# A change to a kernel

A Trainium2 kernel in raw Bass. Each change is traced through the code before it is run; then its result is given, and at the end why.

## The inputs

From the reference program:

~~~python
kernel_name = 'mk_sandwich_d2_jaxref_r8_cc9c5e'
~~~

The reference program's inputs, by name, type and shape:

~~~text
L0_attn_x: float32 [4, 1024, 128]
L0_attn_qkv_w: float32 [128, 384]
L0_attn_qkv_b: float32 [384]
L0_attn_out_w: float32 [128, 128]
L0_attn_out_b: float32 [128]
L0_attn_g_attn: float32 [128]
L0_attn_b_attn: float32 [128]
L0_attn_g1: float32 [128]
L0_attn_b1: float32 [128]
L0_attn_g2: float32 [128]
L0_attn_b2: float32 [128]
L0_attn_w_ctx: float32 [128, 128]
L0_attn_w_x: float32 [128, 128]
L0_attn_b_inl: float32 [128]
L0_attn_ff_w1: float32 [128, 512]
L0_attn_ff_b1: float32 [512]
L0_attn_ff_w2: float32 [512, 128]
L0_attn_ff_b2: float32 [128]
L0_ffn_Wg: float32 [128, 8]
L0_ffn_bg: float32 [8]
L0_ffn_W1: float32 [8, 128, 512]
L0_ffn_b1: float32 [8, 512]
L0_ffn_W2: float32 [8, 512, 128]
L0_ffn_b2: float32 [8, 128]
L1_attn_norm_w: float32 [128]
L1_attn_norm_b: float32 [128]
L1_attn_in_proj_w: float32 [128, 512]
L1_attn_conv_w: float32 [256, 4]
L1_attn_conv_b: float32 [256]
L1_attn_x_proj_w: float32 [256, 96]
L1_attn_dt_proj_w: float32 [64, 256]
L1_attn_dt_proj_b: float32 [256]
L1_attn_A_log: float32 [256, 16]
L1_attn_D_param: float32 [256]
L1_attn_out_proj_w: float32 [256, 128]
L1_ffn_g_info: float32 [12, 2, 128]
L1_ffn_W_qkv: float32 [128, 384]
L1_ffn_W_proj: float32 [128, 128]
L1_ffn_b_proj: float32 [128]
~~~

## The kernel

This version passes the check below. Parts that the changes do not touch are left out, as marked.

~~~python
from contextlib import ExitStack
import concourse.bass as bass
from concourse import mybir
F32 = mybir.dt.float32
BF16 = mybir.dt.bfloat16
I32 = mybir.dt.int32
ALU = mybir.AluOpType
ACT = mybir.ActivationFunctionType
AX = mybir.AxisListType
P = 128
B, S, D = 4, 1024, 128
CH = 512
H, HD = 16, 8
SCALE = float(HD) ** -0.5
GH = 4
GROUPS = B * H // GH
# ... lines 17 to 24 left out
QT = S // P
REG = 5
XQ = 32
FF = 512
E = 8
# ... lines 30 to 36 left out
                  ("moe_b2", E), ("norm_w", 1), ("norm_b", 1), ("conv_w", CI * KC), ("conv_b", CI), ("dt_b", CI),
                  ("A_log", CI * DS), ("D_param", CI), ("q_gate", 1), ("proj_b", 1), ("part12", 1), ("part2", 1),
                  ("mask_mul", 1), ("mask_add", 1), ("mask_reg", 1)):
    COLS[_name] = (sum(n for _, n in COLS.values()), _n)
NCOLS = sum(n for _, n in COLS.values())
def build(nc, a, out):
# ... lines 43 to 49 stand in the diff
    dens_o, dens_x = (t.rearrange("b g (j r) n -> b (g j) r n", r=32)[:, :, HD:2 * HD, :] for t in (scratch_o, scratch_x))
    with ExitStack() as ctx:
        def sb(name, shape, dt=F32):
            return ctx.enter_context(nc.sbuf_tensor(name, shape, dt))
        phase_sems = []
        def sem(name):
# ... lines 56 to 61 left out
        x_res = sb("x_res", [P, B * S])
        h0 = sb("h0", [P, B * S])
        v_tok = sb("v_tok", [P, B * QT * D])
# ... lines 65 to 67 left out
        for name, shape, dt in (
                ("cols", [P, NCOLS], F32), ("qkv_w", [P, 3 * D], F32), ("v_bias", [P, CH], F32),
                ("out_w", [P, D], F32), ("w_ctx", [P, D], F32), ("w_x", [P, D], F32),
                ("ff_w1", [P, FF], F32), ("ff_w2", [P, FF // P, D], F32), ("Wg", [P, E], F32), ("bg", [P, CH // P * E], F32),
                ("W1", [P, E, FF], F32), ("W2", [P, E, FF // P, D], F32), ("in_proj_w", [P, 2 * DI], F32),
                ("x_proj_dt", [P, CI, DR], F32), ("x_proj_bc", [P, CI, 3 * 2 * DS], F32), ("dt_proj_w", [DR, DI], F32),
                ("out_proj_w", [P, CI, D], F32), ("qkv2_w", [P, 3 * D], F32), ("proj_w", [P, D], F32),
                ("ident", [P, P], F32), ("mean_w", [P, P], F32), ("centre_w", [P, P], F32),
                ("head_sel", [P, H], F32), ("head_back", [H, P], F32), ("sim_sum", [H, P], F32), ("iota", [P, CH // P, E], F32),
# ... lines 77 to 86 left out
        bc_parts = sb("bc_parts", [6 * DS, S], BF16)
# ... lines 88 to 93 left out
        work = sb("work", [P, NWK, S])
        ps = ctx.enter_context(nc.psum_tensor("ps", [P, 8, CH], F32))
# ... lines 96 to 111 left out
        CONV = work[:, 17:20, :].rearrange("p a n -> p (a n)")[:, 0:CI * (KC - 1 + S)].rearrange("p (i n) -> p i n", i=CI)
        def norm_sems(tag):
            return {k: sem(f"{tag}_{k}") for k in ("centred", "squared", "var", "log", "rstd", "out", "affine")}
        pair = (SQ, RSTD, [bank(c, 0) for c in range(2)], [bank(c, 3) for c in range(2)])
        def norm_pe(pe, s, n, src, ready, tiles=pair):
            sq, _, centred, var = tiles
            for c in range(len(sq)):
                ready(pe, c)
                nc.tensor.matmul(centred[c], w["centre_w"][:, :], src[c], start=True, stop=True).then_inc(s["centred"], 1)
# ... lines 121 to 123 left out
        def norm_act(act, s, n, twice=False, both=None, tiles=pair):
            sq, rstd, centred, var = tiles
            for c in range(len(rstd)):
                act.wait_ge(s["centred"], n + c)
                nc.scalar.activation(sq[c], centred[c], ACT.Square).then_inc(s["squared"], 1)
            for c in range(len(rstd)):
# ... lines 130 to 136 left out
                nc.scalar.activation(rstd[c], var[c], ACT.Ln, bias=bias, scale=scale).then_inc(s["log"], 1)
                act.wait_ge(s["log"], n + c)
                nc.scalar.activation(rstd[c], rstd[c], ACT.Exp, scale=-0.5).then_inc(s["rstd"], 1)
        def norm_dve(dve, s, n, dst, gain=None, shift=None, tiles=pair):
            _, rstd, centred, _ = tiles
            for c in range(len(rstd)):
                dve.wait_ge(s["rstd"], n + c)
                nc.vector.tensor_tensor(dst[c], centred[c], rstd[c], ALU.mult).then_inc(s["out"], 1)
                if gain:
                    dve.wait_ge(s["out"], n + c)
                    nc.vector.tensor_scalar(dst[c], dst[c], col(gain), col(shift), ALU.mult,
                                            ALU.add).then_inc(s["affine"], 1)
        def qkv_sems(tag):
            d = {k: sem(f"{tag}_{k}") for k in ("qk", "v", "qk_sb", "part1", "rest", "part2", "part3", "v_kept")}
# ... lines 151 to 161 left out
        def qkv_act(act, s, n, biased, parts):
            for c in range(2):
# ... lines 164 to 169 left out
                nc.scalar.copy(parts[c][:, 0, :, :], QK32[c]).then_inc(s["part1"], 1)
            for c in range(2):
                act.wait_ge(s["rest"], n + c)
                nc.scalar.copy(parts[c][:, 1, :, :], REST[c]).then_inc(s["part2"], 1)
        def qkv_dve(dve, s, n, b, biased, parts):
            for c in range(2):
                dve.wait_ge(s["v"], n + c)
                dst = v_tok[:, bass.ds(b * S, S)].rearrange("p (g k f) -> p g k f", g=H // GH, k=QT)[:, :, 4 * c:4 * c + 4, :]
                src = bank(c, 3).rearrange("p (k g f) -> p g k f", k=4, g=H // GH)
# ... lines 179 to 185 left out
                nc.vector.tensor_tensor(REST[c], QK32[c], parts[c][:, 0, :, :], ALU.subtract).then_inc(s["rest"], 1)
# ... lines 187 to 200 left out
        NB = 3
# ... lines 202 to 207 left out
        EB = [[work[:, 13 + 2 * i + pr, :].rearrange("p (a n) -> p a n", a=2) for pr in range(2)] for i in range(2)]
        EX = work[:, 18, :].rearrange("p (a n) -> p a n", a=2)
        OS = chunks(17)
        SX = work[:, 20, 0:XQ]
        ZEROS = work[:, 19, :]
        SA = [ps[:, i, :] for i in range(3)]
        SB = [ps[:, 3 + 2 * pr:5 + 2 * pr, :] for pr in range(2)]
        OB = ps[:, 7, :]
# ... lines 216 to 220 left out
        def attention(tag, causal):
            NX = 0 if causal else 1
# ... lines 223 to 232 left out
            NU = 2 * NP1
# ... lines 234 to 272 left out
            loaded = [sem(f"{tag}_loaded{p}") for p in range(NB)]
            s_xrows = [sem(f"{tag}_xrows{p}") for p in range(NB)]
            m_rows = [sem(f"{tag}_m_rows{p}") for p in range(NB)]
# ... lines 276 to 282 left out
            def sp_load(sp, gi, p):
                for j in range(GH):
                    r = RT * (j % 2)
                    sp.dma_start(KP[p][r:r + HR, j // 2, :], scratch_k[gi * GH + j, :, :]).then_inc(loaded[p], 16)
                    sp.dma_start(q_cols(p, j, 0, S)[r:r + HR, :], scratch_q[gi * GH + j, :, :]).then_inc(loaded[p], 16)
# ... lines 288 to 295 left out
            def sp_store(sp, gi, o):
# ... lines 297 to 299 left out
                else:
                    q = 1 if o else 0
                    dst = scratch_o.rearrange("b g p n -> (b g) p n")[gi, :, q * CH:(q + 1) * CH]
                    sp.dma_start(dst, OS[q]).then_inc(o_stored[o], 16)
# ... lines 304 to 312 left out
            def pe_max(pe, gi, p, k, i):
                base = gi * (NU + 1)
                if i == 0:
                    pe.wait_ge(loaded[p], k * LOAD)
                if i == NP1:
                    pe.wait_ge(sems["scores1_read"], base + NU - 1)
# ... lines 319 to 322 left out
                if pr == "x":
                    pe.wait_ge(s_xrows[p], 16 * GH)
                    pe.wait_ge(sems["scores1_read"], base + 1 + 2 * i - 1)
# ... lines 326 to 337 left out
                for par in range(2):
                    u = 2 * i + par
                    pe.wait_ge(sems["scores1_read"], base + 1 + max(0, u - 2))
                    rows = slice(RT * par, RT * par + HR)
                    dst = SA[u % 3]
                    mm = nc.tensor.matmul(dst[:, 0:width], q_cols(p, 2 * pr + par, qt * P, P)[rows, :],
                                          KP[p][rows, pr, half * CH:half * CH + width], start=True, stop=not diag)
                if diag:
                    for part in range(2):
                        for par in range(2):
                            dst = SA[(2 * i + par) % 3]
# ... lines 349 to 382 left out
            def pe_values(pe, gi, p, n):
# ... lines 384 to 400 left out
                for j in range(GH):
                    src = EB[slot_at[n]][j // 2][:, j % 2, off:CH]
                    mm = nc.tensor.matmul(OB[32 * j:32 * j + 32, off:CH], VP[p][:, kc, j, :], src,
                                          start=(kc == 0), stop=(kc == lastk[qh]))
                mm.then_inc(sems["pv_done"], 1)
            def pe_step(pe, gi, p, k, ahead):
                def maxima(items):
                    for d, i in items:
                        if d <= ahead:
                            pe_max(pe, gi + d, (p + d) % NB, k + (p + d) // NB, i)
                for n in range(NQ):
# ... lines 412 to 415 left out
                    elif ahead:
                        pe_scores(pe, gi + 1, (p + 1) % NB, k + (p + 1) // NB, n + 2 - NQ)
# ... lines 418 to 435 left out
            def act_copy(act, gi, o):
                act.wait_ge(sems["pv_done"], gi * NQ + ends[o] + 1)
                act.wait_ge(o_stored[o], gi * 16 + 16)
                dst, src = (SX, OB[:, 0:XQ]) if NX and o == 1 else (OS[1 if o else 0], OB)
                nc.scalar.copy(dst, src).then_inc(sems["o_sb"], 1)
            def dve_max(dve, gi, p, i):
# ... lines 442 to 446 left out
                for par in range(2):
                    if pr == "x":
                        dst = m_cat[:, par, 32:33]
                    else:
                        at = QT * (2 * pr + par) + qt
                        dst = m_cat[:, half, at:at + 1]
                    nc.vector.tensor_reduce(dst, SA[(2 * i + par) % 3][:, 0:width], AX.X,
# ... lines 454 to 472 left out
            def dve_step(dve, gi, p, ahead):
                for n in range(NQ):
                    for d, i in plan[2 * n] + plan[2 * n + 1]:
                        if d <= ahead:
                            dve_max(dve, gi + d, (p + d) % NB, i)
            return dict(locals())
        def run_attention(tag, causal, loads=()):
# ... lines 480 to 482 left out
            v_init, s_w2 = sem(f"{tag}_v_init"), sem(f"{tag}_w")
            s_init = [sem(f"{tag}_init{p}") for p in range(NB)]
            s_xrows = t["s_xrows"]
            with nc.Block() as block:
                @block.sync
                def _(sp):
                    for q in range(NO):
                        sp.sem_inc(t["o_stored"][q], 16)
                    for g in range(NB):
# ... lines 492 to 497 left out
                    t["sp_rows"](sp, 0, 0)
                    for name in loads:
                        dst = w[name][tuple(slice(None) for _ in w[name].shape)]
                        sp.dma_start(dst, a[name]).then_inc(s_w2, 16)
                    for g in range(GROUPS):
# ... lines 503 to 514 stand in the diff
                def _(pe):
                    for i in range(NP1 + 1):
                        t["pe_max"](pe, 0, 0, 1, i)
                    for i in range(LEAD):
                        t["pe_max"](pe, 1, 1, 1, i)
                    for n in range(2):
                        t["pe_scores"](pe, 0, 0, 1, n)
                    for g in range(GROUPS):
                        t["pe_step"](pe, g, g % NB, g // NB + 1, ahead[g])
                @block.scalar
                def _(act):
                    act.preload_act_table_set("natural_log_exp_and_others")
                    for g in range(GROUPS):
                        t["act_step"](act, g, g % NB, g > 0)
                    t["act_copy"](act, GROUPS - 1, NO - 1)
                @block.vector
                def _(dve):
# ... lines 532 to 537 left out
                    for g in range(GROUPS):
                        t["dve_step"](dve, g, g % NB, ahead[g])
                def pool_v(pool, gi, p):
                    rows = v_tok[:, bass.ds(gi * (QT * GH * HD), QT * GH * HD)].rearrange(
# ... lines 542 to 544 left out
                def _(pool):
                    for p in range(1, NB):
                        pool.memset(KP[p], 1.0).then_inc(s_init[p], 1)
                    for p in range(NB):
                        pool.memset(VP[p], 0.0).then_inc(v_init, 1)
                        pool.wait_ge(v_init, 2 * p + 1)
# ... lines 551 to 556 stand in the diff
                        pool.wait_ge(sems["pv_done"], (g - NB + 1) * NQ)
                        pool_v(pool, g, g % NB)
        s_w, s_halves, s_zero = sem("s_w"), sem("s_halves"), sem("s_zero")
        s_gate, s_rows0 = [sem(f"s_gate{i}") for i in range(8)], sem("s_rows0")
        zero_tile = work[:, 1, :].bitcast(BF16)[:, 0:S]
        with nc.Block() as block:
            @block.sync
            def _(sp):
                for name in early:
                    dst = w[name][tuple(slice(None) for _ in w[name].shape)]
                    sp.dma_start(dst, a[name]).then_inc(s_w, 16)
                for name, of in halves:
                    for r in (0, RT):
                        src = a[of].rearrange("(h i) n -> i h n", h=2)
                        sp.dma_start(w[name][r:r + RT, :, :], src).then_inc(s_halves, 16)
                sp.wait_ge(s_halves, 16 * 2 * len(halves))
                sp.wait_ge(s_zero, 1)
                for b in range(B):
# ... lines 575 to 577 left out
                sp.wait_ge(s_rows0, 16 * 2 * B)
# ... lines 579 to 627 left out
        with nc.Block() as block:
            @block.sync
            def _(sp):
# ... lines 631 to 633 left out
                def load(b):
                    for c in range(2):
                        sp.wait_ge(a_free, b * 2 + c + 1)
                        sp.dma_start(XIN[c], x_dram[bass.ds(b * QT + 4 * c, 4), :, :].rearrange("t p f -> p t f")
                                     ).then_inc(a_x[c], 16)
                load(0)
                with sp.Fori(0, B // 2 - 1) as i:
                    for s in range(2):
                        b = i * 2 + s
                        load(b + 1)
                        qkv_store(sp, a_qkv, b * 2 + 1, b, a_stored[s], A_PARTS[s])
                load(B - 1)
                for s in range(2):
                    qkv_store(sp, a_qkv, (B - 2 + s) * 2 + 1, B - 2 + s, a_stored[s], A_PARTS[s])
                for s in range(2):
                    for c in range(2):
                        sp.wait_ge(a_stored[s][c], STORED * (B // 2) + 16)
            @block.tensor
            def _(pe):
                pe.sem_inc(a_free, 2)
                with pe.Fori(0, B) as b:
# ... lines 655 to 663 left out
                    def normed(pe, c):
                        pe.wait_ge(a_norm["affine"], b * 2 + c + 1)
                        pe.wait_ge(a_norm["log"], b * 2 + c + 1)
# ... lines 667 to 678 left out
            def _(dve):
                dve.sem_inc(a_centred_read, 1)
                with dve.Fori(0, B // 2) as i:
                    for s in range(2):
# ... lines 683 to 687 left out
                        for c in range(2):
# ... lines 689 to 693 left out
                            dve.wait_ge(a_norm["rstd"], n + c)
# ... lines 695 to 701 left out
            def _(pool):
                with pool.Fori(0, B) as b:
                    for c in range(2):
                        pool.wait_ge(a_copied, b * 2 + c + 1)
                        nc.gpsimd.tensor_copy(x_res[:, bass.ds(b * S + c * CH, CH)], XR[c]).then_inc(a_kept, 1)
# ... lines 707 to 709 left out
        C = 4
# ... lines 711 to 728 left out
        with nc.Block() as block:
            @block.sync
            def _(sp):
                def load(t):
                    for c in range(C):
                        src = heads_o[t * 2 + c // 2, :, :, (c % 2) * CH:(c % 2 + 1) * CH]
                        sp.dma_start(G_OL[c], src).then_inc(g_ol[c], 16)
                        src = dens_o[t * 2 + c // 2, :, :, (c % 2) * CH:(c % 2 + 1) * CH]
                        sp.dma_start(G_DEN[c], src).then_inc(g_ol[c], 16)
# ... lines 738 to 864 left out
                            nc.gpsimd.tensor_tensor(G_CW[c], G_GV[c], FACTOR, ALU.mult).then_inc(cs["scaled"], 1)
                            pool.wait_ge(cs["scaled"], t * (2 * STEPS - 2) + 2 * s + c // 2 + 1)
                            nc.gpsimd.tensor_tensor(G_CW[c], G_CW[c], G_XS[c], ALU.subtract).then_inc(cs["drag"][c], 1)
        end_phase()
        TB = B * S // P
        NBK = TB + E - 1
# ... lines 871 to 882 stand in the diff
        IOTA_E, TRI, IOTA_B, IOTA_K = cols_at(10, TB * E), cols_at(10, P, 256), cols_at(10, TB, 384), cols_at(10, NBK, 416)
        CMP = cols_at(10, E * NBK, 512)
        TRI_D = cols_at(11, P)
        GMAX, GMIN, POS, POS_I, OWNER_I = (cols_at(11, 40, 128 + 40 * i) for i in range(5))
        POS_I, OWNER_I = POS_I.bitcast(I32), OWNER_I.bitcast(I32)
        N_E, NB_E, END_E, BASE_E, OWNER = (cols_at(11, n, 328 + 40 * i) for i, n in enumerate((E, E, E, E, NBK)))
        DIAG = [cols_at(11, P, 640 + P * i) for i in range(2)]
        BIAS = cols_at(12, E * (D + M)).rearrange("p (e n) -> p e n", e=E)
        WSZ = FF + D + M
        WS = [cols_at(13, WSZ, 64 + WSZ * i) for i in range(3)]
        XB = [cols_at(15, RW, RW * i) for i in range(NX_B)]
        XT = [cols_at(16, P, 64 + P * i) for i in range(2)]
        STAT = [cols_at(16, 6, 320 + 16 * i) for i in range(3)]
        MV = [cols_at(16, 4, 368 + 16 * i) for i in range(3)]
        SLOT_I = [cols_at(16, 1, 416 + 4 * i).bitcast(I32) for i in range(4)]
        HS_M = chunks(19)
        YB = [cols_at(20, P, P * i) for i in range(4)]
        YR = [cols_at(20, P, 512 + P * i) for i in range(3)]
        m_bank = [[ps[:, 2 * c + i, :] for i in range(2)] for c in range(C)]
        m_tiles = (M_SQ, M_RSTD, [m_bank[c][0] for c in range(C)], [m_bank[c][1] for c in range(C)])
        T_PS, H_PS, Y_PS = ([ps[:, k + i, :] for i in range(2)] for k in (0, 2, 4))
        PRE_PS, CNT_PS = ps[:, 6, 0:TB * E], ps[:, 7, 0:TB * E]
        BIAS_PS = ps[:, 6:8, :].rearrange("p a n -> p (a n)")
        ln = norm_sems("m_norm")
# ... lines 907 to 913 stand in the diff
        with nc.Block() as block:
            @block.sync
# ... lines 916 to 931 stand in the diff
                    src = [x_res[:, (t * C + c) * CH:(t * C + c + 1) * CH] for c in range(C)]
                    def banks_free(pe, c):
                        if t:
                            pe.wait_ge(ms["x_tok"], (t - 1) * C + c + 1)
                            pe.wait_ge(ms["logit"], (t - 1) * C + c + 1)
                    norm_pe(pe, ln, t * C + 1, src, banks_free, tiles=m_tiles)
                    for c in range(C):
                        pe.wait_ge(ln["out"], t * C + c + 1)
                        for k in range(CH // P):
                            mm = nc.tensor.matmul(m_bank[c][1][:, k * E:(k + 1) * E], M_NRM[t][c][:, k * P:(k + 1) * P],
                                                  w["Wg"][:, :], start=True, stop=True)
                        mm.then_inc(ms["gates"], 1)
                        for k in range(CH // P):
                            mm = nc.tensor.transpose(m_bank[c][0][:, k * P:(k + 1) * P], M_NRM[t][c][:, k * P:(k + 1) * P],
                                                     w["ident"][:, :])
                        mm.then_inc(ms["turned"], 1)
                pe.wait_ge(ms["x_tok"], 2 * C)
# ... lines 949 to 952 left out
                for e in range(E):
# ... lines 954 to 956 left out
                    nc.tensor.matmul(BIAS_PS[:, e * D:(e + 1) * D], ONES[:, 0:P], DIAG[e % 2], start=True,
                                     stop=True).then_inc(ms["bias_ps"], 1)
                def turn(i):
                    pe.wait_ge(xb_in[i % NX_B], 16 * (i // NX_B + 1))
                    if i >= 2:
                        pe.wait_ge(ms["xt"], i - 1)
                    nc.tensor.transpose(T_PS[i % 2][:, 0:P], XB[i % NX_B][:, 0:D], w["ident"][:, :]).then_inc(ms["block_t"], 1)
                turn(0)
                pe.wait_ge(ms["owner"], 1)
                for i in range(NBK + 1):
                    if i < NBK:
# ... lines 968 to 975 left out
                    if i + 1 < NBK:
                        turn(i + 1)
                    if i:
                        k = i - 1
                        owner = pe.value_load(OWNER_I[0:1, k:k + 1], min_val=0, max_val=E - 1)
                        pe.wait_ge(ms["relu"], M * (k + 1))
                        if k >= 2:
                            pe.wait_ge(ms["y_sb"], k - 1)
                        for m in range(M):
                            mm = nc.tensor.matmul(Y_PS[k % 2][:, 0:D], HS_M[k % 2][:, m * P:(m + 1) * P],
                                                  w["W2"][:, bass.ds(owner, 1), m, :].rearrange("p a d -> p (a d)"),
                                                  start=(m == 0), stop=(m == M - 1))
                        mm.then_inc(ms["out"], 1)
                for k in range(TB // 4):
                    pe.wait_ge(fetched[k], 64)
                    if k >= 4:
                        pe.wait_ge(ms["added"], k - 3)
                    for j in range(4):
                        mm = nc.tensor.transpose(ps[:, k % 4, j * P:(j + 1) * P], Y_TOK[:, 4 * k + j, :], w["ident"][:, :])
                    mm.then_inc(ms["back"], 1)
            @block.scalar
            def _(act):
                act.preload_act_table_set("natural_log_exp_and_others")
                for t in range(2):
# ... lines 1000 to 1007 stand in the diff
                            act.wait_ge(ms["out"], i - 1)
                        act.wait_ge(ms["hidden"], i + 1)
                        for m in range(M):
                            nc.scalar.activation(HS_M[i % 2][:, m * P:(m + 1) * P], H_PS[i % 2][:, m * P:(m + 1) * P], ACT.Relu,
                                                 bias=WS[i % 3][:, FF + D + m:FF + D + m + 1]).then_inc(ms["relu"], 1)
                    if i >= 2:
                        k = i - 2
                        mv = MV[k % 3]
                        act.wait_ge(ms["mv"], k + 1)
                        nc.scalar.activation(mv[:, 2:3], mv[:, 1:2], ACT.Ln, bias=eps_col[:, 0:1]).then_inc(ms["log"], 1)
                        act.wait_ge(ms["log"], k + 1)
                        nc.scalar.activation(mv[:, 3:4], mv[:, 2:3], ACT.Exp, scale=-0.5).then_inc(ms["rstd"], 1)
            @block.vector
            def _(dve):
                for t in range(2):
                    norm_dve(dve, ln, t * C + 1, M_NRM[t], tiles=m_tiles)
                    for c in range(C):
                        at = (t * C + c) * 32
                        dve.wait_ge(ms["gates"], t * C + c + 1)
                        nc.vector.tensor_tensor(LOGIT[:, at:at + 32], m_bank[c][1][:, 0:32], w["bg"][:, :],
# ... lines 1028 to 1035 left out
                nc.vector.tensor_reduce(GMAX[:, 0:TB], by_tile(LOGIT), AX.X, ALU.max).then_inc(ms["g_max"], 1)
                dve.wait_ge(ms["g_max"], 1)
                nc.vector.tensor_tensor(by_tile(LESS), by_tile(LOGIT), spread(GMAX[:, 0:TB], E), ALU.is_lt).then_inc(ms["g_less"], 1)
# ... lines 1039 to 1043 left out
                nc.vector.tensor_reduce(GMIN[:, 0:TB], by_tile(CAND), AX.X, ALU.min).then_inc(ms["g_min"], 1)
                dve.wait_ge(ms["g_min"], 1)
                nc.vector.tensor_tensor(HOT.rearrange("p (e j) -> p j e", e=E), by_tile(IOTA_E), spread(GMIN[:, 0:TB], E),
# ... lines 1047 to 1052 left out
                cmp = CMP[:, 0:E * TB].rearrange("p (e j) -> p e j", e=E)
                blocks = IOTA_B.rearrange("p (a j) -> p a j", a=1).broadcast_to([P, E, TB])
                nc.vector.tensor_tensor(cmp, spread(N_E, TB), blocks, ALU.is_gt).then_inc(ms["route"], 1)
# ... lines 1056 to 1064 left out
                first = by_expert(R_T)[:, :, 0:1].rearrange("p e a -> p (e a)")
                dve.wait_ge(ms["route"], 8)
                nc.vector.scalar_tensor_tensor(out=BASE_E, in0=BASE_E, scalar=float(P), in1=first, op0=ALU.mult,
                                               op1=ALU.subtract).then_inc(ms["route"], 1)
                dve.wait_ge(ms["route"], 9)
                nc.vector.tensor_tensor(by_expert(R_T), by_expert(R_PRE), spread(BASE_E, TB), ALU.add).then_inc(ms["route"], 1)
# ... lines 1071 to 1073 left out
                nc.vector.tensor_reduce(POS[:, 0:TB], R_PRE.rearrange("p (e j) -> p j e", e=E), AX.X, ALU.add).then_inc(ms["route"], 1)
                dve.wait_ge(ms["route"], 12)
                nc.vector.tensor_copy(POS_I[:, 0:TB], POS[:, 0:TB]).then_inc(ms["pos"], 1)
                cmp = CMP.rearrange("p (k e) -> p k e", e=E)
                ends = END_E.rearrange("p (a e) -> p a e", a=1).broadcast_to([P, NBK, E])
# ... lines 1079 to 1082 left out
                nc.vector.tensor_scalar(OWNER_I[:, 0:NBK], OWNER, float(E - 1), None, ALU.min).then_inc(ms["owner"], 1)
                hidden_bias = w["cols"][:, COLS["moe_b1"][0]:COLS["moe_b1"][0] + E * M]
                nc.vector.tensor_copy(BIAS[:, :, D:D + M], hidden_bias.rearrange("p (e m) -> p e m", e=E)).then_inc(ms["bias"], 1)
                for e in range(E):
                    if e >= 2:
                        dve.wait_ge(ms["bias_ps"], e - 1)
                    nc.vector.tensor_scalar(DIAG[e % 2], w["ident"][:, :], col("moe_b2", e), None, ALU.mult).then_inc(ms["diag"], 1)
                dve.wait_ge(ms["bias_ps"], E)
                nc.vector.tensor_copy(BIAS[:, :, 0:D], BIAS_PS.rearrange("p (e n) -> p e n", e=E)).then_inc(ms["bias"], 1)
                def take(i):
                    dve.wait_ge(ms["block_t"], i + 1)
# ... lines 1094 to 1099 stand in the diff
                        take(i + 1)
                    if 1 <= i <= NBK:
                        k = i - 1
                        dve.wait_ge(ms["out"], k + 1)
                        nc.vector.tensor_tensor(YR[k % 3], Y_PS[k % 2][:, 0:D], WS[k % 3][:, FF:FF + D],
                                                ALU.add).then_inc(ms["y_sb"], 1)
                        dve.wait_ge(ms["y_sb"], k + 1)
                        nc.vector.bn_stats(STAT[k % 3], YR[k % 3]).then_inc(ms["stat"], 1)
                        dve.wait_ge(ms["stat"], k + 1)
                        if k >= 3:
                            dve.wait_ge(ms["y_norm"], k - 2)
                        nc.vector.bn_aggr(MV[k % 3][:, 0:2], STAT[k % 3]).then_inc(ms["mv"], 1)
                    if i >= 2:
                        k = i - 2
                        dve.wait_ge(ms["rstd"], k + 1)
                        if k >= 4:
                            dve.wait_ge(y_out[k % 4], 16 * (k // 4))
                        nc.vector.tensor_scalar(YB[k % 4], YR[k % 3], MV[k % 3][:, 0:1], MV[k % 3][:, 3:4], ALU.subtract,
                                                ALU.mult).then_inc(ms["y_norm"], 1)
                for k in range(TB // 4):
                    dve.wait_ge(ms["back"], k + 1)
                    at = slice(k * CH, (k + 1) * CH)
                    nc.vector.tensor_tensor(x_res[:, at], ps[:, k % 4, :], x_res[:, at], ALU.add).then_inc(ms["added"], 1)
            @block.gpsimd
            def _(pool):
                pool.iota(IOTA_E, [[0, TB], [1, E]], base=0, channel_multiplier=0, allow_small_or_imprecise_dtypes=True).then_inc(ms["consts"], 1)
                pool.iota(TRI_D, [[1, P]], base=0, channel_multiplier=-1, allow_small_or_imprecise_dtypes=True).then_inc(ms["consts"], 1)
# ... lines 1127 to 1139 stand in the diff
                        pool.wait_ge(ms["y_sb"], i - 2)
                    nc.gpsimd.tensor_copy(WS[i % 3][:, 0:FF], w["W1"][:, bass.ds(e, 1), :].rearrange(
# ... lines 1142 to 1152 stand in the diff
        DA = [ps[:, 2 + h, :] for h in range(2)]
        HS = [[work[:, k, :] for k in ks] for ks in ((17, 18), (2, 4))]
        CR = [work[:, k, :] for k in (1, 3)]
        SP1 = [[work[:, 15 + c, i * CH:(i + 1) * CH] for i in range(CI)] for c in range(2)]
        SP2 = chunks(20)
        YT = DBU
# ... lines 1159 to 1173 left out
        def cols_of(b, c):
            return bass.ds(b * S + c * CH, CH)
        with nc.Block() as block:
            @block.sync
            def _(sp):
                for c in range(2):
                    sp.sem_inc(c_stored[c], 16)
                for b in range(B):
                    qkv_store(sp, qs, b * 2 + 1, b, c_stored, PARTS)
                for c in range(2):
                    sp.wait_ge(c_stored[c], STORED * B + 16)
            @block.tensor
            def _(pe):
                for b in range(B):
# ... lines 1188 to 1262 left out
            def _(act):
                for b in range(B):
# ... lines 1265 to 1283 left out
                    for c in range(2):
                        act.wait_ge(cs["xp"], n + c)
                        nc.scalar.copy(DT[c], bank(c, 1)[0:DR, :]).then_inc(cs["dt"], 1)
# ... lines 1287 to 1297 left out
                    for k in range(DS):
                        for i in range(CI):
# ... lines 1300 to 1304 left out
                            if i == 0:
# ... lines 1306 to 1308 left out
                                nc.scalar.copy(CR[k % 2], ps[:, 0:2, :].rearrange("p a n -> p (a n)")).then_inc(cs["c_sb"], 1)
# ... lines 1310 to 1320 left out
            def _(dve):
# ... lines 1322 to 1324 left out
                for b in range(B):
# ... lines 1326 to 1333 left out
                    for c in range(2):
                        for tap in range(KC):
                            for i in range(CI):
                                k = b * 16 + c * 8 + 2 * tap + i + 1
                                src = CONV[:, i, c * CH + tap:c * CH + tap + CH]
# ... lines 1339 to 1418 left out
                    for c in range(2):
                        dve.wait_ge(cs["sim"], n + c)
                        nc.vector.tensor_scalar(h0[:, cols_of(b, c)], bank(c, 2), 1.0, None, ALU.mult).then_inc(cs["sim_kept"], 1)
                        first = REG if c == 0 else 0
                        nc.vector.tensor_reduce(lim_part[c][:, 0:1], bank(c, 2)[:, first:CH], AX.X, ALU.min)
                        nc.vector.tensor_reduce(lim_part[c][:, 1:2], bank(c, 2)[:, first:CH], AX.X, ALU.max).then_inc(cs["lim_part"], 1)
# ... lines 1425 to 1447 left out
        with nc.Block() as block:
# ... lines 1449 to 1473 left out
            def _(sp):
                for b in range(0, B, 2):
                    sp.wait_ge(d_regs, b + 2)
                    for k, (dram, row) in enumerate(((scratch_q, R_MASK), (scratch_q, R_MASK + 1), (scratch_k, R_MASK),
                                                     (scratch_k, R_MASK + 1))):
                        dst = dram[b * H:(b + 2) * H, row, :].rearrange("(b h) n -> h b n", b=2)
                        src = mask_rows[32 * k:32 * k + H, b * S:(b + 2) * S].rearrange("h (b n) -> h b n", b=2)
                        sp.dma_start(dst, src).then_inc(d_stored, 16)
                sp.wait_ge(d_stored, 16 * 4 * (B // 2))
# ... lines 1483 to 1485 left out
        fs = {k: sem("f_" + k) for k in ("x_log", "x_inv", "x_norm", "den_log", "den_inv", "ol", "reg_sum", "reg", "proj", "ao", "xr", "turned", "y_sb", "ox")}
# ... lines 1487 to 1499 left out
        with nc.Block() as block:
            @block.sync
            def _(sp):
# ... lines 1503 to 1505 left out
                for t in range(TRIPS):
                    for c in range(NC):
                        src = heads_o[2 * t + c // 2, :, :, (c % 2) * CH:(c % 2 + 1) * CH]
                        sp.dma_start(F_OL[t][c], src).then_inc(f_ol[t], 16)
                        src = dens_o[2 * t + c // 2, :, :, (c % 2) * CH:(c % 2 + 1) * CH]
                        sp.dma_start(F_DEN[t][c], src).then_inc(f_ol[t], 16)
                for t in range(TRIPS):
                    for c in range(NC):
                        sp.wait_ge(fs["y_sb"], t * NC + c + 1)
# ... lines 1515 to 1519 left out
            def _(pe):
                for t in range(TRIPS):
                    n = t * NC + 1
                    pe.wait_ge(fs["reg"], 2 * t + 2)
                    for c in range(NC):
                        pe.wait_ge(fs["ol"], n + c)
                        if t:
                            pe.wait_ge(fs["y_sb"], n - NC + c)
# ... lines 1528 to 1536 left out
            def _(act):
                act.preload_act_table_set("natural_log_exp_and_others")
                act.wait_ge(fs["ox"], 32 * B)
# ... lines 1540 to 1542 left out
                for t in range(TRIPS):
# ... lines 1544 to 1550 left out
                    for c in range(NC):
# ... lines 1552 to 1554 left out
                        nc.scalar.copy(F_YO[c], acc[c]).then_inc(fs["y_sb"], 1)
# ... lines 1556 to 1640 left out
~~~

## The check

Each version is built for the chip and then run in the instruction-level simulator with its race detector on. The run must end, and the outputs must be finite and agree with the reference within bounds. A version can fail by a data race, a semaphore race, a deadlock, NaN or inf, wrong values, a read of memory that it has not written, or a refusal by the build. The simulator fills memory that was never written with NaN and refuses most reads of bytes that still belong to an earlier tile.

## Change 1, to the kernel above

~~~diff
--- before.py
+++ after.py
@@ -43,7 +43,9 @@
     scratch_q = nc.dram_tensor("scratch_q", [B * H, HR, S], BF16).ap()
     scratch_k = nc.dram_tensor("scratch_k", [B * H, HR, S], BF16).ap()
     ROWS = B * S + (E - 1) * P
-    scratch_xs, scratch_ys = (nc.dram_tensor(name, [ROWS, D], F32).ap() for name in ("scratch_xs", "scratch_ys"))
+    ROW = D + 4
+    scratch_xs = nc.dram_tensor("scratch_xs", [ROWS, ROW], F32).ap()
+    scratch_yt = nc.dram_tensor("scratch_yt", [B * S + P, D], F32).ap()
     scratch_o = nc.dram_tensor("scratch_o", [B, H // GH, P, S], F32).ap()
     scratch_x = nc.dram_tensor("scratch_x", [B, H // GH, P, XQ], F32).ap()
     heads_o, heads_x = (t.rearrange("b g (j r) n -> b (g j) r n", r=32)[:, :, 0:HD, :] for t in (scratch_o, scratch_x))
@@ -503,12 +505,13 @@
                         t["sp_step"](sp, g, g % NB, g + 1 < GROUPS, g + NB < GROUPS)
                     if loads:
                         sp.wait_ge(s_w2, 16 * len(loads))
-                        sp.wait_ge(v_init, 2 * NB + 1)
-                        for at in range(0, ROWS, 8 * P):
-                            n = min(8, (ROWS - at) // P)
-                            dst = scratch_xs[at:at + n * P, :].rearrange("(p r) d -> p (r d)", p=P)
-                            sp.dma_start(dst, ZEROS[:, 0:n * D]).then_inc(s_w2, 16)
-                        sp.wait_ge(s_w2, 16 * (len(loads) + (ROWS + 8 * P - 1) // (8 * P)))
+                        sp.wait_ge(v_init, 2 * NB + 2)
+                        for at in range(0, ROWS, 7 * P):
+                            n = min(7, (ROWS - at) // P)
+                            dst = scratch_xs[at:at + n * P, :].rearrange("(r p) d -> p r d", p=P)
+                            src = ZEROS[:, 0:n * ROW].rearrange("p (r n) -> p r n", r=n)
+                            sp.dma_start(dst, src).then_inc(s_w2, 16)
+                        sp.wait_ge(s_w2, 16 * (len(loads) + (ROWS + 7 * P - 1) // (7 * P)))
                     for q in range(NO):
                         sp.wait_ge(t["o_stored"][q], 16 * (GROUPS + 1))
                 @block.tensor
@@ -551,6 +554,10 @@
                         pool.memset(VP[p][:, :, :, HD:2 * HD], 1.0).then_inc(v_init, 1)
                         pool.wait_ge(v_init, 2 * p + 2)
                     pool.memset(ZEROS, 0.0).then_inc(v_init, 1)
+                    pool.wait_ge(v_init, 2 * NB + 1)
+                    rest = ZEROS[:, 0:7 * ROW].rearrange("p (r n) -> p r n", r=7)[:, :, D:ROW]
+                    pool.iota(rest, [[0, 7], [0, ROW - D]], base=B * S, channel_multiplier=1,
+                              allow_small_or_imprecise_dtypes=True).then_inc(v_init, 1)
                     for g in range(NB):
                         pool_v(pool, g, g)
                     for g in range(NB, GROUPS):
@@ -871,12 +878,12 @@
         C = 4
         M = FF // P
         NX_B = 8
-        RW = D
+        RW = D + 4
         def cols_at(slot, n, at=0):
             return flat[:, slot * S + at:slot * S + at + n]
         M_SQ, M_RSTD = (chunks(2 * i) + chunks(2 * i + 1) for i in range(2))
         M_NRM = [chunks(4 + 2 * t) + chunks(5 + 2 * t) for t in range(2)]
-        X_TOK = v_tok[:, :].rearrange("p (j d) -> p j d", j=TB)
+        X_TOK = [v_tok[:, j * RW:(j + 1) * RW] for j in range(TB - 1)] + [cols_at(18, RW)]
         Y_TOK = h0[:, :].rearrange("p (j d) -> p j d", j=TB)
         LOGIT, LESS, CAND, R_PRE = (cols_at(8, TB * E, i * TB * E) for i in range(4))
         HOT, R_INC, R_T, ONES = (cols_at(9, TB * E, i * TB * E) for i in range(4))
@@ -907,7 +914,7 @@
         ms = {k: sem("m_" + k) for k in (
             "consts", "tri", "gates", "turned", "x_tok", "logit", "g_max", "g_less", "g_cand", "g_min", "hot", "counts", "count",
             "route", "pos", "owner", "scattered", "diag", "bias_ps", "bias", "staged", "block_t", "xt", "hidden", "relu",
-            "out", "y_sb", "stat", "mv", "log", "rstd", "y_norm", "back", "added")}
+            "out", "y_sb", "stat", "mv", "log", "rstd", "y_norm", "back", "added", "slots", "number")}
         xb_in = [sem(f"m_xb{i}") for i in range(NX_B)]
         y_out = [sem(f"m_y_out{i}") for i in range(4)]
         fetched = [sem(f"m_fetched{i}") for i in range(TB // 4)]
@@ -916,16 +923,16 @@
             def _(sp):
                 def load(i):
                     if i >= NX_B:
-                        sp.wait_ge(ms["block_t"], i - NX_B + 1)
+                        sp.wait_ge(ms["slots"], i - NX_B + 1)
                     sp.dma_start(XB[i % NX_B], scratch_xs[i * P:(i + 1) * P, :]).then_inc(xb_in[i % NX_B], 16)
                 sp.wait_ge(ms["scattered"], 16 * TB)
-                for i in range(6):
+                for i in range(NBK):
                     load(i)
-                for i in range(NBK):
-                    if i + 6 < NBK:
-                        load(i + 6)
-                    sp.wait_ge(ms["y_norm"], i + 1)
-                    sp.dma_start(scratch_ys[i * P:(i + 1) * P, :], YB[i % 4]).then_inc(y_out[i % 4], 16)
+                for k in range(4):
+                    sp.wait_ge(y_out[k], 16 * ((NBK - k + 3) // 4))
+                for k in range(TB // 4):
+                    src = scratch_yt[k * CH:(k + 1) * CH, :].rearrange("(j p) d -> p j d", p=P)
+                    sp.dma_start(Y_TOK[:, 4 * k:4 * k + 4, :], src).then_inc(fetched[k], 16)
             @block.tensor
             def _(pe):
                 for t in range(2):
@@ -1000,8 +1007,14 @@
                     norm_act(act, ln, t * C + 1, tiles=m_tiles)
                     for c in range(C):
                         act.wait_ge(ms["turned"], t * C + c + 1)
-                        dst = v_tok[:, (t * C + c) * CH:(t * C + c + 1) * CH]
-                        nc.scalar.copy(dst, m_bank[c][0]).then_inc(ms["x_tok"], 1)
+                        first = (t * C + c) * 4
+                        if first + 4 < TB:
+                            dst = v_tok[:, first * RW:(first + 4) * RW].rearrange("p (j n) -> p j n", j=4)[:, :, 0:D]
+                            nc.scalar.copy(dst, m_bank[c][0].rearrange("p (j n) -> p j n", j=4)).then_inc(ms["x_tok"], 1)
+                        else:
+                            dst = v_tok[:, first * RW:(first + 3) * RW].rearrange("p (j n) -> p j n", j=3)[:, :, 0:D]
+                            nc.scalar.copy(dst, m_bank[c][0][:, 0:3 * D].rearrange("p (j n) -> p j n", j=3))
+                            nc.scalar.copy(X_TOK[TB - 1][:, 0:D], m_bank[c][0][:, 3 * D:4 * D]).then_inc(ms["x_tok"], 1)
                 for i in range(NBK + 2):
                     if i < NBK:
                         if i >= 2:
@@ -1094,6 +1107,9 @@
                     if i >= 2:
                         dve.wait_ge(ms["hidden"], i - 1)
                     nc.vector.tensor_copy(XT[i % 2], T_PS[i % 2][:, 0:P]).then_inc(ms["xt"], 1)
+                    if i >= 4:
+                        dve.wait_ge(y_out[i % 4], 16 * (i // 4))
+                    nc.vector.tensor_copy(SLOT_I[i % 4], XB[i % NX_B][:, D:D + 1]).then_inc(ms["slots"], 1)
                 take(0)
                 for i in range(NBK + 2):
                     if i + 1 < NBK:
@@ -1127,13 +1143,24 @@
                 pool.iota(IOTA_B, [[P, TB]], base=0, channel_multiplier=0, allow_small_or_imprecise_dtypes=True).then_inc(ms["consts"], 1)
                 pool.iota(IOTA_K, [[1, NBK]], base=0, channel_multiplier=0, allow_small_or_imprecise_dtypes=True).then_inc(ms["consts"], 1)
                 pool.memset(ONES, 1.0).then_inc(ms["consts"], 1)
+                number = v_tok[:, 0:(TB - 1) * RW].rearrange("p (j n) -> p j n", n=RW)[:, :, D:D + 4]
+                pool.iota(number, [[P, TB - 1], [0, 4]], base=0, channel_multiplier=1,
+                          allow_small_or_imprecise_dtypes=True).then_inc(ms["number"], 1)
+                pool.iota(X_TOK[TB - 1][:, D:D + 4], [[0, 4]], base=(TB - 1) * P, channel_multiplier=1,
+                          allow_small_or_imprecise_dtypes=True).then_inc(ms["number"], 1)
+                pool.wait_ge(ms["number"], 2)
                 pool.wait_ge(ms["x_tok"], 2 * C)
                 pool.wait_ge(ms["pos"], 1)
                 for j in range(TB):
                     pool.indirect_dma_start(out=scratch_xs[:, :], out_offset=bass.IndirectOffsetOnAxis(ap=POS_I[:, j:j + 1], axis=0),
-                                            in_=X_TOK[:, j, :], in_offset=None).then_inc(ms["scattered"], 16)
+                                            in_=X_TOK[j], in_offset=None).then_inc(ms["scattered"], 16)
                 pool.wait_ge(ms["owner"], 1)
                 pool.wait_ge(ms["bias"], 2)
+                def place(k):
+                    pool.wait_ge(ms["y_norm"], k + 1)
+                    pool.wait_ge(ms["slots"], k + 1)
+                    pool.indirect_dma_start(out=scratch_yt[:, :], out_offset=bass.IndirectOffsetOnAxis(ap=SLOT_I[k % 4], axis=0),
+                                            in_=YB[k % 4], in_offset=None).then_inc(y_out[k % 4], 16)
                 for i in range(NBK):
                     e = pool.value_load(OWNER_I[0:1, i:i + 1], min_val=0, max_val=E - 1)
                     if i >= 3:
@@ -1142,11 +1169,10 @@
                         "p a n -> p (a n)")).then_inc(ms["staged"], 1)
                     nc.gpsimd.tensor_copy(WS[i % 3][:, FF:WSZ], BIAS[:, bass.ds(e, 1), :].rearrange(
                         "p a n -> p (a n)")).then_inc(ms["staged"], 1)
-                for k in range(4):
-                    pool.wait_ge(y_out[k], 16 * ((NBK - k + 3) // 4))
-                for j in range(TB):
-                    pool.indirect_dma_start(out=Y_TOK[:, j, :], out_offset=None, in_=scratch_ys[:, :],
-                                            in_offset=bass.IndirectOffsetOnAxis(ap=POS_I[:, j:j + 1], axis=0)).then_inc(fetched[j // 4], 16)
+                    if i >= 4:
+                        place(i - 4)
+                for k in range(NBK - 4, NBK):
+                    place(k)
         end_phase()
         CV = [[work[:, 13 + c, i * CH:(i + 1) * CH] for i in range(CI)] for c in range(2)]
         SZ, U, DL, DU, DBU, HC = ([work[:, k + i, :] for i in range(CI)] for k in (5, 7, 9, 11, 15, 19))
~~~

### Trace

1. The hunks in order.
 - DRAM: `scratch_xs` becomes [ROWS, 132]; `scratch_ys` goes, `scratch_yt` [B*S + P, D] comes.
 - Attention sync: the fill takes 7 blocks per DMA and waits for `v_init` at 2*NB + 2.
 - Attention pool: an iota writes columns D:ROW of `ZEROS`, `v_init` +1.
 - MoE layout: `RW` = 132; `X_TOK` is 31 pieces of `v_tok` plus one in work slot 18.
 - Semaphores `slots` and `number`.
 - MoE sync: loads gated by `slots`, stores removed, `Y_TOK` fetched with `fetched[k]` +16.
 - Scalar: strided copies to the new token rows.
 - Vector: `SLOT_I` copies in `take`.
 - Pool: number iotas, 132-wide scatter, `place`, gather removed.

2. Fill sizes. ROWS = 4096 + 896 = 4992. `range(0, 4992, 896)` gives 6 DMAs, the last with n = (4992-4480)/128 = 4. The wait counts (4992+895)//896 = 6. Seven rows of 132 are 924 columns, inside the 1024 of `ZEROS`. Counts agree.

3. `v_init`. Three trips of two increments give 6, the memset of `ZEROS` 7, `pool.wait_ge(v_init, 7)`, the iota 8. Sync waits for 8, so the fill reads finished bytes. The overwrite after the memset has its own wait, which GpSimd needs between dependent instructions. Left-out lines might read `ZEROS`; nothing else printed does.

4. Layout. 31*132 = 4092 of the 4096 columns of `v_tok`. `XB` ends at 8*132 = 1056, column 32 of slot 16, and `XT` starts at 64. `BIAS` ends at column 32 of slot 13, `WS` starts at 64. `SLOT_I` takes 416 to 428, past `MV`, which ends at 404. Slot 18 has no other printed MoE user. No overlap.

5. Token rows. For t=1, c=3, `first` = 28, so the else branch writes pieces 28 to 30 and then piece 31 with the increment. The Trainium skill's PSUM page states that the ScalarE queue is strict FIFO and that engine-attached updates fire on completion, so the one increment covers both copies. For t=1, c=2, `first` = 24 takes the four-piece branch. `x_tok` still reaches 8. The iotas write columns D:D+4, disjoint from the copies, with values 128*j + p, exact in fp32. `pool.wait_ge(ms["number"], 2)` stands ahead of the scatter.

6. `SLOT_I` and `XB`. `take(i)` waits for `block_t`, which PE raises after its `xb_in` wait, so `XB` has landed. `load(8)` waits for `slots` at 1: the PE transpose and the Vector copy of `XB[0]` are both done. `take(4)` waits for `y_out[0]` at 16, which is `place(0)` complete, before overwriting `SLOT_I[0]`. Reuse is ordered.

7. Does `take` against `place` form a cycle? Vector trip 3 calls `take(4)` and needs `place(0)`. Pool reaches it in trip 4 after `y_sb` at 2, which Vector raised in trip 2 (k=1); `y_norm` at 1 came in trip 2 too. Middle: trip 20 calls `take(21)`, needs `place(17)`, in pool trip 21, with `y_sb` at 19 from trip 19 and `y_norm` at 18 from trip 19. Last: trip 37 needs `place(34)`, pool trip 38, `y_sb` at 36 from trip 36. No cycle here. The tail places 35 to 38.

8. Dump rows. Filler rows carry 4096 + p, unique within one block, so one scatter never repeats an index. Across blocks they do repeat: 896 filler rows share 128 dump rows. `place(k)` is ordered only behind `place(k-4)`, through `y_norm` and `y_out`. Two neighbouring blocks with fillers at the same partition write the same DRAM row with no order between them, and DMAs on one queue complete in no fixed order. These rows are never read, so values are safe, but a detector that resolves indexed addresses may object. Whether neighbours collide depends on routing. It stays open as a possible race.

9. End of the places. Sync waits for `y_out` at 16*((39-k+3)//4): 160, 160, 160, 144. Places per residue: 10, 10, 10, 9. These are met. Every row 0 to 4095 of `scratch_yt` has then been written once, so the fetch reads no unwritten row.

10. The fetch itself. Removed: 32 gathers, `.then_inc(fetched[j // 4], 16)`, four per semaphore, 64 each. Added: `for k in range(TB // 4)`, one `sp.dma_start(Y_TOK[:, 4 * k:4 * k + 4, :], src).then_inc(fetched[k], 16)`, so each of the 8 semaphores ends at 16. Who waits? PE has `pe.wait_ge(fetched[k], 64)` in its last loop, and no hunk touches that line. For k=0 it needs 64 and the only incrementer left gives 16.

11. Could anything else raise `fetched[0]`? It is created in the list `fetched`, one per k, and sync's loop visits each k once. No other printed line of the phase increments it, and the old pool gathers are gone. PE therefore stops at the first transposes, `ms["back"]` stays 0, Vector stops at `dve.wait_ge(ms["back"], 1)`, and the block never ends. This holds on every schedule.

12. Weighing. The wait for 64 against a total of 16 is certain and independent of the data. The dump-row overlap in step 8 comes earlier in time but needs colliding neighbours and a detector that follows indirect addresses; the scatters of the passing code show only that indirect writes into one whole tensor are not reported as such. The forecast is a hang at PE's `fetched` wait, with a reported race on the dump rows as second.

Verdict before the run: it deadlocks (chance of passing: 2 in 100).

### Result

The version failed with a data race.

~~~text
RaceCondition: Single-core race (core 0)
WRITE(scratch_yt) without proper synchronization with prior op WRITE(scratch_yt) that updates m_y_out3 to 144, but this WRITE only waited on m_y_out3 >= 128. Both are SDMA packets (numbered per (queue, engine) ring, over the whole run, in the order their producers registered them): prior is packet #67 on SWDGE queue 0 (qPoolDynamic) engine 0; current is packet #68 on SWDGE queue 0 (qPoolDynamic) engine 0: same ring (engine 0), but no packet from #67 up to (not including) #68 carries DMB or WB, and a bit on the later packet itself orders nothing before it. Remedy: DMB or WB on the earlier packe [cut]
Prior Instruction I-15245 :  PL DMACopy out=[dt.float32@scratch_yt_set:[[128, 4224], [1, 128]]] in=[dt.float32@work_set+20864:[[21504, 128], [1, 128]], dt.int32@work_set+16812:[[21504, 128], [1, 1]], R[Pool_last_index_15243]] queue=qPoolDynamic mode=Copy oob_is_err=True cce_op=AluOpType.bypass single_packet=False ant_dge_precooked=False  update:S[m_y_out3]+=16
Current Instruction I-15250 :  PL DMACopy out=[dt.float32@scratch_yt_set:[[128, 4224], [1, 128]]] in=[dt.float32@work_set+20480:[[21504, 128], [1, 128]], dt.int32@work_set+16800:[[21504, 128], [1, 1]], R[Pool_last_index_15248]] queue=qPoolDynamic mode=Copy oob_is_err=True cce_op=AluOpType.bypass single_packet=False ant_dge_precooked=False  update:S[m_y_out0]+=16
~~~

## Trying a fix

Step 8 found it: `m_y_out3` to 144 is `place(35)`, the current write on `m_y_out0` is `place(36)`, which holds only `m_y_out3` >= 128, or `place(31)`. Both write dump rows 4096 + p. The pair needs disjoint dump rows. The `fetched` fault of steps 10 and 11 is mended too.

~~~diff
--- before.py
+++ after.py
@@ -46,5 +46,5 @@
     ROW = D + 4
     scratch_xs = nc.dram_tensor("scratch_xs", [ROWS, ROW], F32).ap()
-    scratch_yt = nc.dram_tensor("scratch_yt", [B * S + P, D], F32).ap()
+    scratch_yt = nc.dram_tensor("scratch_yt", [B * S + 7 * P, D], F32).ap()
     scratch_o = nc.dram_tensor("scratch_o", [B, H // GH, P, S], F32).ap()
     scratch_x = nc.dram_tensor("scratch_x", [B, H // GH, P, XQ], F32).ap()
@@ -557,5 +557,5 @@
                     pool.wait_ge(v_init, 2 * NB + 1)
                     rest = ZEROS[:, 0:7 * ROW].rearrange("p (r n) -> p r n", r=7)[:, :, D:ROW]
-                    pool.iota(rest, [[0, 7], [0, ROW - D]], base=B * S, channel_multiplier=1,
+                    pool.iota(rest, [[P, 7], [0, ROW - D]], base=B * S, channel_multiplier=1,
                               allow_small_or_imprecise_dtypes=True).then_inc(v_init, 1)
                     for g in range(NB):
@@ -995,5 +995,5 @@
                         mm.then_inc(ms["out"], 1)
                 for k in range(TB // 4):
-                    pe.wait_ge(fetched[k], 64)
+                    pe.wait_ge(fetched[k], 16)
                     if k >= 4:
                         pe.wait_ge(ms["added"], k - 3)
~~~

Block k now dumps at 4096 + 128*(k % 7) + p, at most 4991 of 4992 rows. Blocks less than seven apart use different rows; blocks seven apart are ordered, because `place(k)` waits for `slots`, raised behind the `y_out` waits up to k-4. Each `fetched` semaphore gets 16, which PE now awaits. The risks are a detector coarser than rows and a fault in the fetch or a left-out line that the race hid. Chance of passing: 87 in 100.

The patched version passed the check.

The patched version passed, so its three lines together clear the race and the build and run end with agreeing values; no hunk was tested alone, and it was not run on a chip. It cures the overlap: places 35 to 38 stay unordered but use the dump bands 0 to 3. No wait is added and no overlap given up; `scratch_yt` grows by 768 rows. The printed code shows no other place to mend.

## Why change 1 failed

The rule that decides the case is in the message and in the Trainium skill's DMA page: two DMAs on one queue are not ordered in their writes, and the completion semaphore is what orders them. Before the change each block was stored by sync to its own rows of `scratch_ys`, so no order between stores was needed.

In the failing version earlier neighbours were ordered: Vector runs `take(k + 3)` before it raises `y_norm` to k + 1, and for k from 1 to 35 that take waits for `place(k - 1)`. For k = 36 there is no `take(39)`, so this is the first unordered pair. The patched version leaves the last four places unordered and passes, which points to a comparison by rows.

The second fault has a plain rule: a wait may not ask for more than all increments give, and one DMA per `fetched` semaphore gives 16. On a chip the shared dump rows would spoil no output, since the fetch reads only rows 0 to 4095.

The trace in hindsight. Step 8 found the cause, but step 12 ranked it second. Step 8 stopped at "Whether neighbours collide depends on routing" without arithmetic. There are 39 blocks and 896 filler rows. If routing uses at most 37 blocks, blocks 37 and 38 are pure filler and collide at all 128 partitions; eight experts averaging half a block of padding would use about 36. Step 8 was also wrong that `place(k)` is ordered only behind `place(k-4)`: through `take(k + 3)` it is ordered behind `place(k - 1)` for k from 1 to 35, and only places 35 to 38 are open among themselves.

Step 12 granted that the overlap comes earlier, then gave the hang precedence for being certain. It did so by doubting that the detector follows indirect addresses. The pass of the earlier kernel's 32 unordered scatters into `scratch_xs` could not settle that alone, since a detector blind to indirect addresses would pass them too. The reported race shows that it does not ignore such writes.

Steps 10 and 11 hold: the second fault, `pe.wait_ge(fetched[k], 64)` against a total of 16, is real in the code. The race stopped the run first, so the hang was not run. A chip would meet that hang.

To carry over. When padding rows are scattered to dump rows by several DMAs in flight, check that the indices are unique across all DMAs that no semaphore orders, even if the rows are never read; estimate from the block count how likely a collision is before ranking it below a later hang.
